# A change to a kernel

A Trainium2 kernel in raw Bass. Each change is traced through the code before it is run; then its result is given, and at the end why.

## The inputs

From the reference program:

~~~python
kernel_name = 'mk_lm_tower_d2_tok_ids512_r4_52d6c5'
~~~

The reference program's inputs, by name, type and shape:

~~~text
x: int32 [4, 1024]
mask_BS_i1_0: int32 [4, 1024]
L0_tok_tok_emb: float32 [8000, 128]
L0_tok_pos_emb: float32 [1024, 128]
L0_tok_Wq: float32 [2, 128, 128]
L0_tok_Wk: float32 [2, 128, 128]
L0_tok_Wv: float32 [2, 128, 128]
L0_tok_Wo: float32 [2, 128, 128]
L0_tok_bo: float32 [2, 128]
L0_tok_ln1_g: float32 [2, 128]
L0_tok_ln1_b: float32 [2, 128]
L0_tok_ln2_g: float32 [2, 128]
L0_tok_ln2_b: float32 [2, 128]
L0_tok_W1: float32 [2, 128, 512]
L0_tok_b1: float32 [2, 512]
L0_tok_W2: float32 [2, 512, 128]
L0_tok_b2: float32 [2, 128]
L0_attn_gamma: float32 [128]
L0_attn_beta: float32 [128]
L0_attn_w_xyz: float32 [128, 384]
L0_attn_b_xyz: float32 [384]
L0_attn_w_end: float32 [128, 128]
L0_attn_b_end: float32 [128]
L0_ffn_Wr: float32 [8, 128]
L0_ffn_W1: float32 [8, 512, 128]
L0_ffn_W2: float32 [8, 128, 512]
L1_attn_Wq: float32 [128, 128]
L1_attn_Wk: float32 [128, 64]
L1_attn_Wv: float32 [128, 64]
L1_ffn_gate_w: float32 [128, 16]
L1_ffn_gate_b: float32 [16]
L1_ffn_shared_w1: float32 [128, 192]
L1_ffn_shared_b1: float32 [192]
L1_ffn_shared_w2: float32 [96, 128]
L1_ffn_shared_b2: float32 [128]
L1_ffn_shared_act: float32 [5]
L1_ffn_expert_w1: float32 [16, 128, 192]
L1_ffn_expert_b1: float32 [16, 192]
L1_ffn_expert_w2: float32 [16, 96, 128]
L1_ffn_expert_b2: float32 [16, 128]
L1_ffn_expert_act: float32 [16, 5]
~~~

## The kernel

This version passes the check below. Parts that the changes do not touch are left out, as marked.

~~~python
from contextlib import ExitStack
import numpy as np
import concourse.bass as bass
from concourse import mybir
F32 = mybir.dt.float32
BF16 = mybir.dt.bfloat16
F32R = mybir.dt.float32r
I32 = mybir.dt.int32
ALU = mybir.AluOpType
ACT = mybir.ActivationFunctionType
AX_X = mybir.AxisListType.X
P = 128
B, T = 4, 1024
N = B * T
CH = 512
NCH = N // CH
H, HD = 8, 16
U = B * H
VOCAB = 8000
LAYERS = 2
FF = 512
FB = FF // P
# ... lines 23 to 52 left out
    before = dict(calls=0, mx=0, red=0, sc=0, items=0, qk=0, chain=0, init=0, oev=0, stores=0, z=0, rest_v=0, rest_p=0, rest_n=0)
# ... lines 54 to 91 left out
def at(n, step=1):
    return (n + CREDIT) * step
def build(nc, A):
    with ExitStack() as ctx:
# ... lines 96 to 111 left out
        z_scr = [scratch(f"z_scr{x}", (U, HD, T)) for x in range(4)]
        g0_scr = scratch("g0_scr", (N // P, E0, P))
        g1_scr = scratch("g1_scr", (N // P, E1, P))
        xT = sb("xT", [P, N])
# ... lines 116 to 139 left out
        w_e1 = sb("w_e1", [P, E0, FF])
        w_e2 = sb("w_e2", [P, E0, FB, P])
# ... lines 142 to 147 left out
            def take(shape, dt=F32, parts=P):
                n = int(np.prod(shape))
                words = n if dt in (F32, I32) else (n + 1) // 2
                v = work[0:parts, used[0]:used[0] + words]
                used[0] += words
                assert used[0] <= WORK, used[0]
                if dt != F32:
                    v = v.bitcast(dt)
                if len(shape) == 2:
                    v = v.rearrange("p (a b) -> p a b", a=shape[0])
                if len(shape) == 3:
                    v = v.rearrange("p (a b c) -> p a b c", a=shape[0], b=shape[1])
                return v
            return take
        bank = ctx.enter_context(nc.psum_tensor("bank", [P, 8, CH], F32))
        s_const = sem("const_ready")
        s_w = sem("weights_in")
        s_wl = sem("layer_weights_in")
# ... lines 166 to 168 left out
        s_settled = sem("settled")
# ... lines 170 to 173 left out
        def settled(eng):
            eng.sem_inc(s_settled, 1)
# ... lines 176 to 190 left out
        take = area()
# ... lines 192 to 205 left out
        def em_sp(sp):
            sp.dma_start(em_tok, A["x"].rearrange("b (t p) -> (b t) p", p=P)).then_inc(EM["tok"], 16)
            sp.dma_start(em_pos, A["pos"].rearrange("(t p) d -> p t d", p=P)).then_inc(EM["pos"], 16)
            sp.dma_start(em_mi, A["mask"].partition_broadcast(P)).then_inc(EM["mask"], 16)
        def em_sp_mask(sp):
# ... lines 211 to 215 left out
            sp.wait_ge(EM["mask_out"], at(B * H, 16))
        def em_pool(pool):
            pool.wait_ge(EM["idx"], at(1))
            def body(b, p):
                settled(pool)
                pool.tensor_copy(em_cur[p], em_idx[:, bass.ds(b * TB, TB)]).then_inc(EM["cur"], 1)
                pool.wait_ge(EM["cur"], at(b + 1))
                settled(pool)
                for t in range(TB):
                    g, n = t % 4, b * TB + t
                    pool.wait_ge(EM["posed"], at(n + 1 - 4))
                    settled(pool)
                    pool.indirect_dma_start(out=em_row[g], out_offset=None, in_=A["tok"],
                                            in_offset=bass.IndirectOffsetOnAxis(ap=em_cur[p][:, t:t + 1], axis=0),
# ... lines 230 to 241 left out
        def em_dve(v):
# ... lines 243 to 245 left out
            v.tensor_scalar(em_neg, em_f, 0.0, float(VOCAB), ALU.is_lt, ALU.mult).then_inc(EM["idx_f"], 1)
            v.wait_ge(EM["idx_f"], at(2))
            v.tensor_tensor(em_f, em_f, em_neg, ALU.add).then_inc(EM["idx_f"], 1)
# ... lines 249 to 254 left out
            for b in range(B):
# ... lines 256 to 258 left out
            for b in range(B):
                for x in range(3):
                    v.tensor_scalar(em_mr[b][0:1, x, :], mask_f[0:1, b, :], -MASK_PARTS[x], MASK_PARTS[x],
                                    ALU.mult, ALU.add).then_inc(EM["mask_rows"], 1)
            v.wait_ge(EM["pos"], at(1, 16))
            def body(b, p):
                for t in range(TB):
# ... lines 266 to 268 left out
                    v.tensor_tensor(em_sum[g], em_row[g], em_pos[:, t, :], ALU.add).then_inc(EM["posed"], 1)
            em_batches(v, body)
        def em_act(act):
            def body(b, p):
                for t in range(TB):
                    g, n = t % 4, b * TB + t
                    act.wait_ge(EM["turned"], at(n + 1))
                    act.activation(xT[:, bass.ds(n * P, P)], bank[:, g, 0:P], ACT.Copy).then_inc(EM["copied"], 1)
            em_batches(act, body)
        take = area()
# ... lines 279 to 283 left out
        LN_NAMES = ["mean", "cent", "sq", "var", "log", "rstd", "vr", "vrr", "newton", "raw", "norm", "done"]
        def ln_pe(pe, S, base, src):
            for c in range(NCH):
                if c >= 4:
                    pe.wait_ge(S["cent"], at(base + c + 1 - 4))
                pe.matmul(bank[:, c % 4, :], mean_w[:, :], src[:, c * CH:(c + 1) * CH],
                          start=True, stop=True).then_inc(S["mean"], 1)
            for c in range(NCH):
                pe.wait_ge(S["sq"], at(base + c + 1))
                if c >= 4:
                    pe.wait_ge(S["vr"], at(base + c + 1 - 4))
                pe.matmul(bank[:, 4 + c % 4, :], mean_w[:, :], ln_sq[:, c % 4, :],
                          start=True, stop=True).then_inc(S["var"], 1)
        def ln_pool(pool, S, base):
            for c in range(NCH):
                t = ln_t[:, c, :]
                pool.wait_ge(S["vr"], at(base + c + 1))
                pool.tensor_tensor(t, t, ln_r[:, c, :], ALU.mult).then_inc(S["vrr"], 1)
                pool.wait_ge(S["vrr"], at(base + c + 1))
                settled(pool)
                pool.tensor_scalar(t, t, -0.5, 1.5, ALU.mult, ALU.add).then_inc(S["newton"], 1)
        def ln_dve(v, S, base, src, gained=False):
            def norm(c):
                v.wait_ge(S["newton"], at(base + c + 1))
                v.wait_ge(S["raw"], at(base + c + 1))
                out = ln_n[:, c, :] if gained else hT[:, c * CH:(c + 1) * CH]
                v.tensor_tensor(out, ln_n[:, c, :], ln_t[:, c, :], ALU.mult).then_inc(S["norm"], 1)
            for c in range(NCH):
                v.wait_ge(S["mean"], at(base + c + 1))
                v.tensor_tensor(ln_c[:, c, :], src[:, c * CH:(c + 1) * CH], bank[:, c % 4, :],
                                ALU.subtract).then_inc(S["cent"], 1)
            for c in range(NCH):
                v.wait_ge(S["rstd"], at(base + c + 1))
                v.scalar_tensor_tensor(out=ln_t[:, c, :], in0=bank[:, 4 + c % 4, :], scalar=EPS,
                                       in1=ln_r[:, c, :], op0=ALU.add, op1=ALU.mult).then_inc(S["vr"], 1)
                v.tensor_tensor(ln_n[:, c, :], ln_c[:, c, :], ln_r[:, c, :], ALU.mult).then_inc(S["raw"], 1)
# ... lines 320 to 326 stand in the diff
                               bias=gain[1], scale=gain[0]).then_inc(S["done"], 1)
            settled(act)
            act.preload_act_table_set("natural_log_exp_and_others")
            for c in range(NCH):
                act.wait_ge(S["cent"], at(base + c + 1))
                if c >= 4:
                    act.wait_ge(S["var"], at(base + c + 1 - 4))
                act.activation(ln_sq[:, c % 4, :], ln_c[:, c, :], ACT.Square).then_inc(S["sq"], 1)
            for c in range(NCH):
                act.wait_ge(S["var"], at(base + c + 1))
                act.activation(ln_r[:, c, :], bank[:, 4 + c % 4, :], ACT.Ln,
# ... lines 338 to 343 stand in the diff
                for c in range(NCH - 3, NCH):
                    apply(c)
        def qkv_buffers(g):
            take = area()
            r = dict()
# ... lines 349 to 353 left out
            r["v"] = [take([H, 12, HD]) for _ in range(2)]
# ... lines 355 to 359 left out
        QK_NAMES = ["h", "h_used", "mm", "evac", "two", "q", "chain", "pads"]
# ... lines 361 to 366 left out
        def batch_no(g, l, b):
            return (g["before"]["calls"] + l) * B + b
        def pairs(eng, body):
            with eng.Fori(0, B // 2 - 1) as i:
                for p in range(2):
                    body(i, p, True)
            for p in range(2):
                body(B // 2 - 1, p, p == 0)
        def wait_stored(eng, S, l, g, i, p):
            eng.wait_ge(S[f"stored{p}"], at(g["before"]["stores"] + (l * (B // 2) + i) * g["stores"], 16))
        def qkv_pool(pool, S, l, g):
            R = QB[g["mode"]]
            def prepare(i, p):
# ... lines 380 to 382 left out
                settled(pool)
                main = pool.tensor_scalar(R["h"][:, p, g["pad"]:g["pad"] + T], hT[:, bass.ds(b * T, T)], 1.0,
                                          None, ALU.mult)
# ... lines 386 to 389 left out
                pool.tensor_copy(R["h"][:, p, 0:g["pad"]],
                                 hT[:, bass.ds(b * T, 1)].broadcast_to([P, g["pad"]])).then_inc(S["h"], 1)
                pool.tensor_copy(R["h"][:, p, g["pad"] + T:g["nk"]],
                                 hT[:, bass.ds(b * T + T - 1, 1)].broadcast_to([P, g["nk"] - g["pad"] - T])
                                 ).then_inc(S["h"], 1)
            def body(i, p, more):
                if more:
                    prepare(i + p, 1 - p)
                for n, (kind, c, w) in enumerate(qkv_items(g)[:n_qk(g)]):
                    parts = R["qp" if kind == "q" else "kp"][p]
                    c0 = c + (g["pad"] if kind == "k" else 0)
                    pool.wait_ge(S["two"], at(g["before"]["qk"] + (l * B + 2 * i + p) * n_qk(g) + n + 1))
                    pool.tensor_tensor(parts[:, 2, c0:c0 + w], R["f"][:, n % 3, 0:w], parts[:, 1, c0:c0 + w],
# ... lines 403 to 405 left out
        def qkv_pe(pe, S, l, g, wq, wk, wv, wq2=None, wk2=None, bv=None):
            R = QB[g["mode"]]
            items = qkv_items(g)
            def body(i, p, more):
                b = 2 * i + p
                for n, (kind, c, w) in enumerate(items):
                    s = 2 * (n % 3)
                    m = g["before"]["items"] + (l * B + b) * len(items) + n
# ... lines 414 to 416 left out
                    if kind == "v":
                        for t in range(4):
                            hs = R["h"][:, p, (c + t) * g["qt"]:(c + t) * g["qt"] + P]
                            last = pe.matmul(bank[:, s, t * P:(t + 1) * P], hs, wv,
                                             start=True, stop=bv is None)
                            if bv is not None:
                                last = pe.matmul(bank[:, s, t * P:(t + 1) * P], ones_row[:, :], bv,
                                                 start=False, stop=True)
                    else:
                        x = hT[:, bass.ds(b * T + c, w)]
                        last = pe.matmul(bank[:, s, 0:w], wq if kind == "q" else wk, x,
                                         start=True, stop=True)
                        if wq2 is not None:
                            last = pe.matmul(bank[:, s + 1, 0:w], wq2 if kind == "q" else wk2,
                                             x, start=True, stop=True)
                    last.then_inc(S["mm"], 1)
                pe.wait_ge(S["mm"], at(m + 1))
                pe.sem_inc(S["h_used"], 1)
            pairs(pe, body)
        def qkv_act(act, S, l, g, bq=0.0, bk=0.0):
            R = QB[g["mode"]]
            items = qkv_items(g)
            def body(i, p, more):
                b = 2 * i + p
                for n, (kind, c, w) in enumerate(items):
                    s = n % 3
                    m = g["before"]["items"] + (l * B + b) * len(items) + n
                    act.wait_ge(S["mm"], at(m + 1))
# ... lines 445 to 450 left out
                    else:
                        act.wait_ge(S["q"], at(g["before"]["qk"] + (l * B + b) * n_qk(g) + (n + 1 - 3 if n >= 3 else 0)))
# ... lines 453 to 458 left out
        def qkv_dve(v, S, l, g):
# ... lines 460 to 467 left out
            def body(i, p, more):
                b = 2 * i + p
                count = [0]
                base = g["before"]["chain"] + (l * B + b) * g["links"]
                def link(ins):
                    ins.then_inc(S["chain"], 1)
                    count[0] += 1
                    v.wait_ge(S["chain"], at(base + count[0]))
                wait_stored(v, S, l, g, i, p)
                for n, (kind, c, w) in enumerate(items[:n_qk(g)]):
                    s = n % 3
                    f = R["f"][:, s, 0:w]
                    parts = R["qp" if kind == "q" else "kp"][p]
                    c0 = c + (g["pad"] if kind == "k" else 0)
                    v.wait_ge(S["evac"], at(g["before"]["items"] + (l * B + b) * len(items) + n + 1))
# ... lines 483 to 493 left out
                    v.tensor_copy(parts[:, 1, c0:c0 + w], f).then_inc(S["two"], 1)
            pairs(v, body)
        def qkv_sp(sp, S, l, g):
            R = QB[g["mode"]]
            items = qkv_items(g)
            if g["mode"] == "causal":
                sp.dma_start(R["cos"], A["cos"].rearrange("a p t -> p a t")).then_inc(S["rope"], 16)
                sp.dma_start(R["sin"], A["sin"].rearrange("a p t -> p a t")).then_inc(S["rope"], 16)
# ... lines 502 to 519 left out
            for p in range(2):
                wait_stored(sp, S, l, g, B // 2, p)
# ... lines 522 to 552 left out
        def scrambled(scr):
            return scr.rearrange("u d t -> u (d t)").rearrange("u (s h r) -> u s h r", s=8, h=HD)
# ... lines 555 to 584 left out
        def attn_sp(sp, S, l, g):
            R = AB[g["mode"]]
            def load(i, j, start=False):
                u, s = g["slots"] * i + j, slot_sem(S, "load", j)
                rows = g["score_rows"]
# ... lines 590 to 593 left out
                sp.dma_start(R["q"][0:STACK, j, :],
                             q_stack[bass.ds(u, 1), :, 0:g["nq"]].rearrange("u r t -> (u r) t")).then_inc(s, 16)
                sp.dma_start(R["k"][0:rows, j, :],
                             k_stack[bass.ds(u, 1), 0:rows, 0:g["nk"]].rearrange("u r t -> (u r) t")).then_inc(s, 16)
                sp.dma_start(R["vc"][:, j, :, :].rearrange("p t d -> p (t d)"),
                             v_flat[bass.ds(u, 1), :, 0:g["nt"] * HD].rearrange("u p x -> (u p) x")).then_inc(s, 16)
# ... lines 600 to 605 left out
            def store(i, j):
                u, s = g["slots"] * i + j, slot_sem(S, "z", j)
                sp.wait_ge(S["oev"], at(g["before"]["oev"] + (l * U + u + 1) * g["evacs"]))
                for x in g["z_parts"]:
# ... lines 610 to 613 left out
                    else:
                        sp.dma_start(z_scr[x][bass.ds(u, 1), :, :].rearrange("u d t -> (u d) t"), z).then_inc(s, 16)
# ... lines 616 to 637 left out
        def attn_pool(pool, S, l, g):
# ... lines 639 to 649 left out
            def values(i, j, fresh=False):
# ... lines 651 to 667 left out
                link(2, pool.tensor_tensor(R["vt"], v, vb[:, :, 0:HD], ALU.subtract))
                link(3, pool.tensor_copy(vb[:, :, HD:2 * HD], R["vt"]))
                link(4, pool.tensor_tensor(vb[:, :, 2 * HD:3 * HD], R["vt"], vb[:, :, HD:2 * HD], ALU.subtract))
                link(5, pool.tensor_copy(vr[:, :, 0:HD], vb[:, :, 0:HD]))
                pool.tensor_copy(vr[:, :, HD:2 * HD], R["vt"]).then_inc(S["vpad"], 1)
# ... lines 673 to 819 left out
        def attn_act(act, S, l, g):
            R = AB[g["mode"]]
            ring = 3 if g["mode"] == "window" else 4
            settled(act)
            act.preload_act_table(ACT.Exp)
            def exp(i, j, t):
# ... lines 826 to 835 left out
                act.activation(o, x, ACT.Exp, scale=SCALE).then_inc(S["exp"], 1)
# ... lines 837 to 861 left out
        def attn_dve(v, S, l, g):
# ... lines 863 to 884 left out
            def split(i, j):
# ... lines 886 to 889 left out
                if g["late"]:
                    v.tensor_scalar(rest, mt, -1.0, None, ALU.mult).then_inc(S["red"], 1)
                    return
                part = [R["ap"][0:g["nt"], j % 4, x, 0:g["qt"]] for x in range(3)]
                v.tensor_scalar(part[0], mt, -1.0, None, ALU.mult).then_inc(S["chain"], 1)
                v.wait_ge(S["chain"], at(3 * u + 1))
                v.scalar_tensor_tensor(out=rest, in0=mt, scalar=-1.0, in1=part[0], op0=ALU.mult,
# ... lines 897 to 920 left out
            for j in range(2):
                for s in range(len(MS)):
                    maximum(0, j, s)
                if j == 0 or not g["late"]:
                    split(0, j)
# ... lines 926 to 1000 stand in the diff
                                           op1=ALU.add).then_inc(S["x"], 1)
# ... lines 1002 to 1020 stand in the diff
        def ffn_pe(pe, S, l):
            def up(c, g):
                for k in range(FB):
                    pe.wait_ge(S["act"], at((l * NCH + c) * FB + k + 1 - 4))
                    pe.matmul(bank[:, k, :], w_tok1[:, k * P:(k + 1) * P], hT[:, bass.ds(c * CH, CH)],
                              start=True, stop=True).then_inc(S["up"], 1)
# ... lines 1027 to 1034 left out
            with pe.Fori(0, NCH // 2 - 1) as i:
# ... lines 1036 to 1042 left out
        def ffn_act(act, S, l):
            with act.Fori(0, NCH // 2) as i:
# ... lines 1045 to 1051 left out
        def ffn_dve(v, S, l):
            with v.Fori(0, NCH // 2) as i:
                for g in range(2):
                    v.wait_ge(S["down"], at(l * NCH + 2 * i + g + 1))
                    x = xT[:, bass.ds((2 * i + g) * CH, CH)]
                    v.scalar_tensor_tensor(out=x, in0=bank[:, 4 + g, :], scalar=vec_tok[:, 5:6], in1=x,
                                           op0=ALU.add, op1=ALU.add).then_inc(S["x"], 1)
        NT_ = N // P
        take = area()
# ... lines 1061 to 1064 left out
        GA_NAMES = ["mm", "lg", "turn", "tok", "chain", "shift", "exp", "gates", "rows", "copied"]
# ... lines 1066 to 1068 left out
        def gate_pe(pe, S, E, wr):
            with pe.Fori(0, NCH // 2) as i:
                for g in range(2):
                    n = 2 * i + g
                    pe.wait_ge(S["lg"], at(n + 1 - 2))
                    pe.matmul(bank[0:E, g, :], wr, hT[:, bass.ds(n * CH, CH)], start=True, stop=True
                              ).then_inc(S["mm"], 1)
                    pe.wait_ge(S["lg"], at(n + 1))
                    pe.wait_ge(S["tok"], at(n + 1 - 2))
                    settled(pe)
# ... lines 1079 to 1085 left out
            last.then_inc(S["rows"], 1)
        def gate_act(act, S, E, bias):
            with act.Fori(0, NCH // 2) as i:
                for g in range(2):
                    n = 2 * i + g
                    act.wait_ge(S["mm"], at(n + 1))
# ... lines 1092 to 1095 left out
            act.activation(key, key, ACT.Exp).then_inc(S["exp"], 1)
        def gate_dve(v, S, E):
# ... lines 1098 to 1105 left out
            def pick(one, source, top):
                link(v.tensor_reduce(top, source, AX_X, ALU.max))
                link(v.tensor_tensor(key, source, wide(top), ALU.is_equal))
                link(v.tensor_tensor(key, key, order, ALU.mult))
# ... lines 1110 to 1113 left out
            with v.Fori(0, NCH // 2) as i:
                for g in range(2):
                    n = 2 * i + g
                    v.wait_ge(S["turn"], at(n + 1))
                    v.tensor_copy(ga_buf[0][:, bass.ds(n * 4 * E, 4 * E)], bank[:, 2 + g, 0:4 * E]
# ... lines 1119 to 1121 left out
            link(v.tensor_scalar(w, first, -1.0, 1.0, ALU.mult, ALU.add))
            link(v.tensor_tensor(w, w, lt, ALU.mult))
# ... lines 1124 to 1132 left out
            v.tensor_tensor(w, key, wide(ga_m[3]), ALU.mult).then_inc(S["gates"], 1)
            v.wait_ge(S["rows"], at(1))
# ... lines 1135 to 1142 left out
        take = area()
# ... lines 1144 to 1191 left out
        def moe_dve(v, S):
            with v.Fori(0, NCH) as c:
                for e in range(E0):
# ... lines 1195 to 1198 left out
                    v.tensor_tensor(mo_t[:, e % 2, :], bank[:, 4 + e % 2, :], mo_g[:, e % 4, :],
                                    ALU.mult).then_inc(S["t"], 1)
                    v.wait_ge(S["t"], at(n + 1))
                    x = xT[:, bass.ds(c * CH, CH)]
                    v.tensor_tensor(x, x, mo_t[:, e % 2, :], ALU.add).then_inc(S["x"], 1)
# ... lines 1204 to 1207 left out
        take = area()
# ... lines 1209 to 1226 left out
        def rows(k):
# ... lines 1228 to 1249 left out
        def swi_sp(sp, S):
            for dst, src in ((sw_wg, A["sw1g"]), (sw_wu, A["sw1u"]), (sw_w2, A["sw2"]), (sw_p, A["sact"]),
                             (sw_eb[0:E2], A["sb2"])):
                sp.dma_start(dst, src).then_inc(S["w"], 16)
            sp.wait_ge(S["ones"], at(1))
            with sp.Fori(0, NCH) as c:
                sp.wait_ge(S["down"], at(c * KB))
                sp.dma_start(sw_cw[0:E1, :].rearrange("e (t q) -> e t q", t=4),
                             g1_scr[bass.ds(c * 4, 4), :, :].rearrange("t e q -> e t q")).then_inc(S["cw"], 16)
# ... lines 1259 to 1264 left out
        def swi_pool(pool, S):
            pool.memset(sw_cw[0:E2, :], 1.0).then_inc(S["ones"], 1)
            with pool.Fori(0, NCH) as c:
                for k in range(GB):
# ... lines 1269 to 1271 left out
                    pool.tensor_tensor(sw_u[:, k % 4, :], sw_u[:, k % 4, :], sw_g[:, k % 4, :],
                                       ALU.mult).then_inc(S["u"], 1)
        def swi_pe(pe, S):
            def hidden(c, k):
                m = rows(k)
                for x, (w, done, read) in enumerate(((sw_wg, S["hg"], S["gt"]), (sw_wu, S["hu"], S["ut"]))):
                    pe.wait_ge(read, over(c, k, 3))
                    pe.matmul(bank[0:m, 3 * x + k % 3, :], w[:, k * P:k * P + m],
                              hT[:, bass.ds(c * CH, CH)], start=True, stop=True).then_inc(done, 1)
# ... lines 1281 to 1301 left out
        def swi_act(act, S):
            act.wait_ge(S["prep"], at(1))
            act.activation(sw_c, sw_c, ACT.Exp, scale=-1.0).then_inc(S["prep"], 1)
            act.wait_ge(S["prep"], at(2))
            act.activation(sw_c, sw_c, ACT.Ln, bias=one_t[:, 0:1]).then_inc(S["prep"], 1)
# ... lines 1307 to 1315 left out
            def chunk(c, more):
                for k in range(KB):
# ... lines 1318 to 1324 left out
                    act.activation(sw_sg[0:m, slot(k, 2), :], sw_gg[0:m, slot(k, 4), :], ACT.Sigmoid,
                                   scale=sw_p[0:m, 2, k:k + 1]).then_inc(S["sg"], 1)
# ... lines 1327 to 1332 left out
        def swi_dve(v, S):
            raw = sw_p[:, 5:7, :]
# ... lines 1335 to 1338 left out
            v.scalar_tensor_tensor(out=sw_c, in0=raw, scalar=0.0, in1=sw_c, op0=ALU.max,
                                   op1=ALU.add).then_inc(S["prep"], 1)
            v.wait_ge(S["prep"], at(4))
            v.tensor_scalar(sw_n, sw_c, -1.0, None, ALU.mult).then_inc(S["prep"], 1)
            for x, part in enumerate((sw_n[:, 1, :], sw_c[:, 1, :], sw_p[:, 1, :])):
                v.wait_ge(S["prep"], at(5 + x))
                v.tensor_tensor(part, part, sw_p[:, 4, :], ALU.add).then_inc(S["prep"], 1)
            v.wait_ge(S["prep"], at(8))
            def clip(c, k):
                n, m = c * KB + k, rows(k)
# ... lines 1349 to 1356 left out
            def product(c, k):
                n, m = c * KB + k, rows(k)
                v.wait_ge(S["sg"], at(n + 1))
                v.scalar_tensor_tensor(out=sw_t[0:m, k % 2, :], in0=sw_sg[0:m, slot(k, 2), :],
                                       scalar=sw_p[0:m, 3, k:k + 1], in1=sw_gg[0:m, slot(k, 4), :],
                                       op0=ALU.mult, op1=ALU.mult).then_inc(S["t"], 1)
# ... lines 1363 to 1366 left out
                v.tensor_tensor(sw_o[0:m, k % 3, :], sw_t[0:m, k % 2, :], sw_u[0:m, slot(k, 4), :],
                                ALU.mult).then_inc(S["o"], 1)
            def chunk(c, more):
# ... lines 1370 to 1376 left out
                x = xT[:, bass.ds(c * CH, CH)]
                v.tensor_tensor(x, x, bank[:, 6, :], ALU.add).then_inc(S["x"], 1)
            clip(0, 0)
            clip(0, 1)
            with v.Fori(0, NCH - 1) as c:
                chunk(c, True)
            chunk(NCH - 1, False)
        take = area()
# ... lines 1385 to 1387 left out
        def fin_dve(v):
            with v.Fori(0, NCH // 2) as i:
                for g in range(2):
                    v.wait_ge(FI["turned"], at(2 * i + g + 1 - 2))
                    v.tensor_copy(fi_s[:, g, :], xT[:, bass.ds((2 * i + g) * CH, CH)]).then_inc(FI["staged"], 1)
        def fin_pe(pe):
            with pe.Fori(0, NCH // 2) as i:
# ... lines 1395 to 1400 left out
        def fin_act(act):
            with act.Fori(0, NCH // 2) as i:
# ... lines 1403 to 1406 left out
        def fin_sp(sp):
            with sp.Fori(0, NCH // 2) as i:
                for g in range(2):
                    sp.wait_ge(FI["copied"], at(2 * i + g + 1))
                    sp.dma_start(A["out"][bass.ds((2 * i + g) * CH, CH), :].rearrange("(t q) d -> q t d", q=P),
# ... lines 1412 to 1416 left out
        LN = sems("ln", LN_NAMES)
        QKV = sems("qkv", QK_NAMES, QK_DMA)
        AT = sems("attn", AT_NAMES, AT_DMA)
        OU = sems("out", OU_NAMES, OU_DMA)
# ... lines 1421 to 1428 left out
        def vt(i):
            return vec_tok[:, i:i + 1]
# ... lines 1431 to 1439 left out
        def _(sp):
            started(sp, 1)
            em_sp(sp)
            for dst, src in ((w_a0, A["a0_w"]), (vec_a0, A["a0_v"]), (bv_a0, A["a0_bv"]), (w_a1, A["a1_w"]),
                             (wr0, A["wr0"]), (wr1, A["wr1"]), (br1, A["br1"])):
# ... lines 1445 to 1452 stand in the diff
                    shape = "o p a b -> (o p) a b" if len(dst.shape) == 3 else "o p a -> (o p) a"
                    s = src[bass.ds(l, 1)]
                    sp.dma_start(dst[:], s.rearrange(shape)).then_inc(s_wl, 16)
                phase_end(sp, "ln1", l)
                qkv_sp(sp, QKV, l, win)
# ... lines 1458 to 1460 left out
                out_sp(sp, OU, l, parts=False)
                phase_end(sp, "out", l)
                phase_end(sp, "ln2", l)
                phase_end(sp, "ffn", l)
            phase_end(sp, "ln3")
            phase_end(sp, "res")
# ... lines 1467 to 1472 stand in the diff
            phase_end(sp, "out0")
            phase_end(sp, "ln5")
            gate_sp(sp, G0, E0, g0_scr)
            phase_end(sp, "gate0")
            moe_sp(sp, MO)
# ... lines 1478 to 1483 left out
            out_sp(sp, OU, LAYERS + 1, scramble=True)
# ... lines 1485 to 1492 left out
        def _(pool):
# ... lines 1494 to 1507 left out
            def keep(m, pattern, base, mult):
                return pool.affine_select(out=m, in_=m, compare_op=ALU.is_ge, fill=OUTSIDE, base=base,
                                          pattern=pattern, channel_multiplier=mult)
# ... lines 1511 to 1516 left out
            link(pool.affine_select(out=ident[:, :], in_=ident[:, :], compare_op=ALU.not_equal, fill=1.0,
                                    base=0, pattern=[[-1, P]], channel_multiplier=1))
            link(pool.affine_select(out=identb[:, :], in_=identb[:, :], compare_op=ALU.not_equal, fill=1.0,
                                    base=0, pattern=[[-1, P]], channel_multiplier=1))
            pool.sem_inc(s_const, 1)
            em_pool(pool)
            for j in range(SLOTS):
                for x in (2, 3):
                    pool.tensor_scalar(vr_all[:, j, :, x * HD:(x + 1) * HD],
                                       mean_w[:, :].rearrange("p (t d) -> p t d", d=HD), 0.0, float(x - 2),
                                       ALU.mult, ALU.add)
# ... lines 1528 to 1534 left out
            with pool.Fori(0, LAYERS) as l:
                ln_pool(pool, LN, l * (2 * NCH))
# ... lines 1537 to 1541 left out
                out_pool(pool, OU, l, parts=False)
                phase_end(pool, "out", l)
                ln_pool(pool, LN, l * (2 * NCH) + NCH)
                phase_end(pool, "ln2", l)
                phase_end(pool, "ffn", l)
            ln_pool(pool, LN, ln_at(4))
            phase_end(pool, "ln3")
            phase_end(pool, "res")
            ln_pool(pool, LN, ln_at(5))
# ... lines 1551 to 1555 left out
            out_pool(pool, OU, LAYERS)
            phase_end(pool, "out0")
            ln_pool(pool, LN, ln_at(6))
# ... lines 1559 to 1561 left out
            ln_pool(pool, LN, ln_at(7))
# ... lines 1563 to 1567 left out
            out_pool(pool, OU, LAYERS + 1)
            phase_end(pool, "out1")
            ln_pool(pool, LN, ln_at(8))
            phase_end(pool, "ln7")
            phase_end(pool, "gate1")
            swi_pool(pool, SW)
            phase_end(pool, "swi")
        @block.tensor
        def _(pe):
            started(pe, 2)
            pe.wait_ge(s_const, 2)
# ... lines 1579 to 1586 stand in the diff
                phase_end(pe, "qkv", l)
                attn_pe(pe, AT, l, win)
                phase_end(pe, "attn", l)
                out_pe(pe, OU, l, w_tok[:, 3, :])
                phase_end(pe, "out", l)
                ln_pe(pe, LN, l * (2 * NCH) + NCH, xT)
# ... lines 1593 to 1599 stand in the diff
            ln_pe(pe, LN, ln_at(5), hT)
            phase_end(pe, "ln4")
            qkv_pe(pe, QKV, 0, full, w_a0[:, 0, :], w_a0[:, 1, :], w_a0[:, 2, :], bv=bv_a0[:, :])
            phase_end(pe, "qkv0")
            attn_pe(pe, AT, 0, full)
            phase_end(pe, "attn0")
            out_pe(pe, OU, LAYERS, w_a0[:, 3, :])
            phase_end(pe, "out0")
            ln_pe(pe, LN, ln_at(6), xT)
# ... lines 1609 to 1614 stand in the diff
            phase_end(pe, "ln6")
            qkv_pe(pe, QKV, 0, causal, w_a1[:, 0, :], w_a1[:, 2, :], w_a1[:, 4, :],
                   wq2=w_a1[:, 1, :], wk2=w_a1[:, 3, :])
            phase_end(pe, "qkv1")
            attn_pe(pe, AT, 0, causal)
            phase_end(pe, "attn1")
            phase_end(pe, "out1")
            ln_pe(pe, LN, ln_at(8), xT)
# ... lines 1623 to 1629 left out
        def _(v):
# ... lines 1631 to 1633 left out
            with v.Fori(0, LAYERS) as l:
                ln_dve(v, LN, l * (2 * NCH), xT, gained=True)
                phase_end(v, "ln1", l)
                qkv_dve(v, QKV, l, win)
                phase_end(v, "qkv", l)
                attn_dve(v, AT, l, win)
                phase_end(v, "attn", l)
                out_dve(v, OU, l, vt(4), parts=False)
                phase_end(v, "out", l)
                ln_dve(v, LN, l * (2 * NCH) + NCH, xT, gained=True)
# ... lines 1644 to 1650 stand in the diff
                x = xT[:, bass.ds(c * CH, CH)]
                v.tensor_tensor(x, x, hT[:, bass.ds(c * CH, CH)], ALU.add).then_inc(RE["x"], 1)
            v.wait_ge(RE["x"], at(NCH))
            phase_end(v, "res")
            ln_dve(v, LN, ln_at(5), hT, gained=True)
# ... lines 1656 to 1660 left out
            out_dve(v, OU, LAYERS, va(4))
            phase_end(v, "out0")
            ln_dve(v, LN, ln_at(6), xT)
# ... lines 1664 to 1668 left out
            ln_dve(v, LN, ln_at(7), xT)
# ... lines 1670 to 1674 left out
            out_dve(v, OU, LAYERS + 1, None, project=False)
            phase_end(v, "out1")
            ln_dve(v, LN, ln_at(8), xT)
# ... lines 1678 to 1682 left out
            fin_dve(v)
        @block.scalar
        def _(act):
            started(act, 4)
            em_act(act)
# ... lines 1688 to 1694 stand in the diff
                attn_act(act, AT, l, win)
                phase_end(act, "attn", l)
                out_act(act, OU, l, parts=False)
                phase_end(act, "out", l)
                ln_act(act, LN, l * (2 * NCH) + NCH, (vt(2), vt(3)))
# ... lines 1700 to 1706 stand in the diff
            ln_act(act, LN, ln_at(5), (va(0), va(1)))
            phase_end(act, "ln4")
            qkv_act(act, QKV, 0, full, bq=va(2), bk=va(3))
            phase_end(act, "qkv0")
            attn_act(act, AT, 0, full)
            phase_end(act, "attn0")
            out_act(act, OU, LAYERS)
            phase_end(act, "out0")
            ln_act(act, LN, ln_at(6), None)
# ... lines 1716 to 1720 left out
            ln_act(act, LN, ln_at(7), None)
# ... lines 1722 to 1726 left out
            out_act(act, OU, LAYERS + 1)
            phase_end(act, "out1")
            ln_act(act, LN, ln_at(8), None)
# ... lines 1730 to 1747 left out
def kernel(**inputs):
# ... lines 1749 to 1754 left out
    def blocks(rows):
        short = -len(rows) % P
        rows = np.concatenate([rows, np.zeros((short, rows.shape[1]), rows.dtype)])
        return rows.reshape(-1, P, rows.shape[1]).transpose(1, 0, 2)
# ... lines 1759 to 1761 left out
    twice = np.concatenate([np.arange(HD) + HD * (h // 2) for h in range(H)])
    twice_swap = np.concatenate([(np.arange(HD) ^ 1) + HD * (h // 2) for h in range(H)])
# ... lines 1764 to 1771 left out
    arrays = {
# ... lines 1773 to 1775 left out
        "tok_w2": x[t + "W2"].reshape(LAYERS, FB, P, P).transpose(0, 2, 1, 3),
        "tok_v": pack(x[t + "ln1_g"], x[t + "ln1_b"], x[t + "ln2_g"], x[t + "ln2_b"], x[t + "bo"], x[t + "b2"]),
        "tok_b1": x[t + "b1"].reshape(LAYERS, FB, P).transpose(0, 2, 1),
# ... lines 1779 to 1785 left out
        "e1": x[f + "W1"].transpose(2, 0, 1),
        "e2": x[f + "W2"].reshape(E0, P, FB, P).transpose(3, 0, 2, 1),
# ... lines 1788 to 1803 left out
    return r.results[0]["out"].reshape(B, T, P)
~~~

## The check

Each version is built for the chip and then run in the instruction-level simulator with its race detector on. The run must end, and the outputs must be finite and agree with the reference within bounds. A version can fail by a data race, a semaphore race, a deadlock, NaN or inf, wrong values, a read of memory that it has not written, or a refusal by the build. The simulator fills memory that was never written with NaN and refuses most reads of bytes that still belong to an earlier tile.

## Change 1, to the kernel above

~~~diff
--- before.py
+++ after.py
@@ -320,7 +320,7 @@
                 if c:
                     norm(c - 1)
             norm(NCH - 1)
-        def ln_act(act, S, base, gain):
+        def ln_act(act, S, base, gain, weights=None):
             def apply(c):
                 act.wait_ge(S["norm"], at(base + c + 1))
                 act.activation(hT[:, c * CH:(c + 1) * CH], ln_n[:, c, :], ACT.Identity,
@@ -338,6 +338,9 @@
                                bias=eps_t[:, 0:1]).then_inc(S["log"], 1)
                 act.wait_ge(S["log"], at(base + c + 1))
                 act.activation(ln_r[:, c, :], ln_r[:, c, :], ACT.Exp, scale=-0.5).then_inc(S["rstd"], 1)
+                if c == 3 and weights is not None:
+                    act.wait_ge(s_wl, weights)
+                    settled(act)
                 if gain is not None and c >= 3:
                     apply(c - 3)
             if gain is not None:
@@ -926,75 +929,80 @@
             rest_of(0, 0, 0)
             rest_of(0, 0, 1)
             walk(v, g, body)
+        OR = 4
         take = area()
-        ou_n = take([2, CH])
-        ou_n1 = take([2, CH])
-        ou_n2 = take([2, CH])
-        ou_d = take([2, CH])
-        ou_z = take([2, CH])
-        ou_r = take([2, CH])
-        ou_t = take([2, CH])
+        ou_n = take([OR, CH])
+        ou_n1 = take([OR, CH])
+        ou_n2 = take([OR, CH])
+        ou_d = take([OR, CH])
+        ou_z = take([OR, CH])
+        ou_r = take([OR, CH])
+        ou_t = take([OR, CH])
         OU_NAMES = ["n1", "n2", "log", "rec", "dr", "newton", "raw", "z", "mm", "x"]
-        OU_DMA = ["in0", "in1"]
-        def out_loads(l, b, parts):
-            if parts:
-                return 2 * LAYERS * B + 4 * ((l - LAYERS) * B + b)
-            return 2 * (l * B + b)
+        OU_DMA = ["in0", "in1", "in2", "in3"]
+        def out_in(S, l, c, parts):
+            uses = NCH // OR
+            before = 2 * uses * (LAYERS if parts else l) + (4 * uses * (l - LAYERS) if parts else 0)
+            return S[f"in{c % OR}"], at(before + (4 if parts else 2) * (c // OR + 1), 16)
         def out_sp(sp, S, l, scramble=False, parts=True):
-            with sp.Fori(0, B) as b:
-                for g in range(2):
-                    n = l * NCH + 2 * b + g
-                    sp.wait_ge(S["z"], at(n + 1 - 2))
-                    for buf, src in ((ou_d, z_scr[3]), (ou_n, z_scr[0]), (ou_n1, z_scr[1]), (ou_n2, z_scr[2]))[
-                            0:4 if parts else 2]:
-                        if scramble:
-                            rows = scrambled(src).rearrange("u s h r -> u (s h) r").rearrange(
-                                "(b k m) p r -> b m p k r", k=H // 2, m=2)
-                            sp.dma_start(buf[:, g, :].rearrange("p (k r) -> p k r", r=P),
-                                         rows[bass.ds(b, 1), g, :, :, :].rearrange("b p k r -> (b p) k r")
-                                         ).then_inc(S["in0"] if g == 0 else S["in1"], 16)
-                            continue
-                        sp.dma_start(buf[:, g, :], src[bass.ds(b * H, H), :, g * CH:(g + 1) * CH].rearrange(
-                            "u d t -> (u d) t")).then_inc(S["in0"] if g == 0 else S["in1"], 16)
+            for c in range(NCH):
+                b, g, s = c // 2, c % 2, S[f"in{c % OR}"]
+                if c >= OR:
+                    sp.wait_ge(S["z"], at(l * NCH + c + 1 - OR))
+                for buf, src in ((ou_d, z_scr[3]), (ou_n, z_scr[0]), (ou_n1, z_scr[1]), (ou_n2, z_scr[2]))[
+                        0:4 if parts else 2]:
+                    if scramble:
+                        rows = scrambled(src).rearrange("u s h r -> u (s h) r").rearrange(
+                            "(b k m) p r -> b m p k r", k=H // 2, m=2)
+                        sp.dma_start(buf[:, c % OR, :].rearrange("p (k r) -> p k r", r=P), rows[b, g, :, :, :]
+                                     ).then_inc(s, 16)
+                    else:
+                        sp.dma_start(buf[:, c % OR, :], src[b * H:(b + 1) * H, :, g * CH:(g + 1) * CH].rearrange(
+                            "u d t -> (u d) t")).then_inc(s, 16)
         def out_act(act, S, l, parts=True):
             settled(act)
             act.preload_act_table_set("natural_log_exp_and_others")
-            with act.Fori(0, B) as b:
-                for g in range(2):
-                    n = l * NCH + 2 * b + g
-                    act.wait_ge(S["in0"] if g == 0 else S["in1"], at(out_loads(l, b + 1, parts), 16))
-                    act.wait_ge(S["z"], at(n + 1 - 2))
-                    act.activation(ou_r[:, g, :], ou_d[:, g, :], ACT.Ln).then_inc(S["log"], 1)
-                    act.wait_ge(S["log"], at(n + 1))
-                    act.activation(ou_r[:, g, :], ou_r[:, g, :], ACT.Exp, scale=-1.0).then_inc(S["rec"], 1)
+            for c in range(NCH):
+                n, g = l * NCH + c, c % OR
+                act.wait_ge(*out_in(S, l, c, parts))
+                if c >= OR:
+                    act.wait_ge(S["z"], at(n + 1 - OR))
+                act.activation(ou_r[:, g, :], ou_d[:, g, :], ACT.Ln).then_inc(S["log"], 1)
+                act.wait_ge(S["log"], at(n + 1))
+                act.activation(ou_r[:, g, :], ou_r[:, g, :], ACT.Exp, scale=-1.0).then_inc(S["rec"], 1)
         def out_pool(pool, S, l, parts=True):
-            with pool.Fori(0, B) as b:
-                for g in range(2):
-                    n = l * NCH + 2 * b + g
-                    if parts:
-                        pool.wait_ge(S["in0"] if g == 0 else S["in1"], at(out_loads(l, b + 1, parts), 16))
-                        pool.tensor_tensor(ou_n[:, g, :], ou_n[:, g, :], ou_n1[:, g, :], ALU.add).then_inc(S["n1"], 1)
-                    pool.wait_ge(S["rec"], at(n + 1))
-                    pool.wait_ge(S["z"], at(n + 1 - 2))
-                    pool.tensor_tensor(ou_t[:, g, :], ou_d[:, g, :], ou_r[:, g, :], ALU.mult).then_inc(S["dr"], 1)
-                    pool.wait_ge(S["dr"], at(n + 1))
-                    settled(pool)
-                    pool.tensor_scalar(ou_t[:, g, :], ou_t[:, g, :], -1.0, 2.0, ALU.mult, ALU.add
-                                       ).then_inc(S["newton"], 1)
+            for c in range(NCH):
+                n, g = l * NCH + c, c % OR
+                if parts:
+                    pool.wait_ge(*out_in(S, l, c, parts))
+                    pool.tensor_tensor(ou_n[:, g, :], ou_n[:, g, :], ou_n1[:, g, :], ALU.add).then_inc(S["n1"], 1)
+                pool.wait_ge(S["rec"], at(n + 1))
+                if c >= OR:
+                    pool.wait_ge(S["z"], at(n + 1 - OR))
+                pool.tensor_tensor(ou_t[:, g, :], ou_d[:, g, :], ou_r[:, g, :], ALU.mult).then_inc(S["dr"], 1)
+                pool.wait_ge(S["dr"], at(n + 1))
+                settled(pool)
+                pool.tensor_scalar(ou_t[:, g, :], ou_t[:, g, :], -1.0, 2.0, ALU.mult, ALU.add
+                                   ).then_inc(S["newton"], 1)
         def out_dve(v, S, l, bias, project=True, parts=True):
-            def z(n, g):
+            def raw(c):
+                n, g = l * NCH + c, c % OR
                 if parts:
                     v.wait_ge(S["n1"], at(n + 1 - LAYERS * NCH))
                     v.tensor_tensor(ou_n[:, g, :], ou_n[:, g, :], ou_n2[:, g, :], ALU.add).then_inc(S["n2"], 1)
                     v.wait_ge(S["n2"], at(n + 1 - LAYERS * NCH))
                 v.wait_ge(S["rec"], at(n + 1))
-                v.wait_ge(S["mm"], at(n + 1 - 2))
+                if c >= OR:
+                    v.wait_ge(S["mm"], at(n + 1 - OR))
                 v.tensor_tensor(ou_z[:, g, :], ou_n[:, g, :], ou_r[:, g, :], ALU.mult).then_inc(S["raw"], 1)
+            def z(c):
+                n, g = l * NCH + c, c % OR
                 v.wait_ge(S["raw"], at(n + 1))
                 v.wait_ge(S["newton"], at(n + 1))
                 v.tensor_tensor(ou_z[:, g, :], ou_z[:, g, :], ou_t[:, g, :], ALU.mult).then_inc(S["z"], 1)
-            def add(n, g, c):
-                x = xT[:, bass.ds(c * CH, CH)]
+            def add(c):
+                n, g = l * NCH + c, c % OR
+                x = xT[:, c * CH:(c + 1) * CH]
                 if project:
                     v.wait_ge(S["mm"], at(n + 1))
                     v.scalar_tensor_tensor(out=x, in0=bank[:, g, :], scalar=bias, in1=x, op0=ALU.add,
@@ -1002,19 +1010,20 @@
                 else:
                     v.wait_ge(S["z"], at(n + 1))
                     v.tensor_tensor(x, x, ou_z[:, g, :], ALU.add).then_inc(S["mm"], 1)
-            with v.Fori(0, B) as b:
-                n = l * NCH + 2 * b
-                z(n, 0)
-                z(n + 1, 1)
-                add(n, 0, 2 * b)
-                add(n + 1, 1, 2 * b + 1)
+            for c in range(NCH + 3):
+                if c >= 3:
+                    add(c - 3)
+                if c < NCH:
+                    raw(c)
+                if 1 <= c <= NCH:
+                    z(c - 1)
         def out_pe(pe, S, l, wo):
-            with pe.Fori(0, B) as b:
-                for g in range(2):
-                    n = l * NCH + 2 * b + g
-                    pe.wait_ge(S["z"], at(n + 1))
-                    pe.wait_ge(S["x"], at(n + 1 - 2))
-                    pe.matmul(bank[:, g, :], wo, ou_z[:, g, :], start=True, stop=True).then_inc(S["mm"], 1)
+            for c in range(NCH):
+                n, g = l * NCH + c, c % OR
+                pe.wait_ge(S["z"], at(n + 1))
+                if c >= OR:
+                    pe.wait_ge(S["x"], at(n + 1 - OR))
+                pe.matmul(bank[:, g, :], wo, ou_z[:, g, :], start=True, stop=True).then_inc(S["mm"], 1)
         take = area()
         ff_r = take([2, FB, CH])
         FF_NAMES = ["up", "act", "down", "x"]
@@ -1445,8 +1454,6 @@
                 sp.dma_start(dst[:], src).then_inc(s_w, 16)
             em_sp_mask(sp)
             phase_end(sp, "em")
-            for dst, src in ((w_e1, A["e1"]), (w_e2, A["e2"])):
-                sp.dma_start(dst[:], src).then_inc(s_w, 16)
             with sp.Fori(0, LAYERS) as l:
                 for dst, src in ((w_tok, A["tok_w"]), (w_tok1, A["tok_w1"]), (w_tok2, A["tok_w2"]),
                                  (vec_tok, A["tok_v"]), (b1_tok, A["tok_b1"])):
@@ -1467,6 +1474,8 @@
             phase_end(sp, "ln4")
             qkv_sp(sp, QKV, 0, full)
             phase_end(sp, "qkv0")
+            for dst, src in ((w_e1, A["e1"]), (w_e2, A["e2"])):
+                sp.dma_start(dst[:], src).then_inc(s_w, 16)
             attn_sp(sp, AT, 0, full)
             phase_end(sp, "attn0")
             out_sp(sp, OU, LAYERS)
@@ -1579,8 +1588,6 @@
             em_pe(pe)
             phase_end(pe, "em")
             with pe.Fori(0, LAYERS) as l:
-                pe.wait_ge(s_wl, (l + 1) * 5 * 16)
-                settled(pe)
                 ln_pe(pe, LN, l * (2 * NCH), xT)
                 phase_end(pe, "ln1", l)
                 qkv_pe(pe, QKV, l, win, w_tok[:, 0, :], w_tok[:, 1, :], w_tok[:, 2, :])
@@ -1593,7 +1600,7 @@
                 phase_end(pe, "ln2", l)
                 ffn_pe(pe, FT, l)
                 phase_end(pe, "ffn", l)
-            pe.wait_ge(s_w, 16 * 9)
+            pe.wait_ge(s_w, 16 * 7)
             ln_pe(pe, LN, ln_at(4), xT)
             phase_end(pe, "ln3")
             phase_end(pe, "res")
@@ -1609,6 +1616,7 @@
             phase_end(pe, "ln5")
             gate_pe(pe, G0, E0, wr0[:, :])
             phase_end(pe, "gate0")
+            pe.wait_ge(s_w, 16 * 9)
             moe_pe(pe, MO)
             phase_end(pe, "moe")
             ln_pe(pe, LN, ln_at(7), xT)
@@ -1644,7 +1652,7 @@
                 phase_end(v, "ln2", l)
                 ffn_dve(v, FT, l)
                 phase_end(v, "ffn", l)
-            v.wait_ge(s_w, 16 * 9)
+            v.wait_ge(s_w, 16 * 7)
             ln_dve(v, LN, ln_at(4), xT)
             phase_end(v, "ln3")
             with v.Fori(0, NCH) as c:
@@ -1688,7 +1696,7 @@
             phase_end(act, "em")
             with act.Fori(0, LAYERS) as l:
                 act.wait_ge(s_wl, (l + 1) * 5 * 16)
-                ln_act(act, LN, l * (2 * NCH), (vt(0), vt(1)))
+                ln_act(act, LN, l * (2 * NCH), (vt(0), vt(1)), weights=(l + 1) * 5 * 16)
                 phase_end(act, "ln1", l)
                 qkv_act(act, QKV, l, win)
                 phase_end(act, "qkv", l)
@@ -1700,7 +1708,7 @@
                 phase_end(act, "ln2", l)
                 ffn_act(act, FT, l)
                 phase_end(act, "ffn", l)
-            act.wait_ge(s_w, 16 * 9)
+            act.wait_ge(s_w, 16 * 7)
             ln_act(act, LN, ln_at(4), None)
             phase_end(act, "ln3")
             phase_end(act, "res")
~~~

### Trace

1. Hunks, in order.
 - `ln_act` gains `weights=None`. At `c == 3` it waits on `s_wl` and calls `settled`.
 - The out stage: `OR = 4`, seven buffers go from `[2, CH]` to `[4, CH]`, DMA semaphores `in0..in3`, `out_in` replaces `out_loads`, Fori loops over batches become Python loops over 8 chunks, and PSUM banks 0-3 replace 0-1.
 - `out_dve` is split into `raw`, `z`, `add` over `range(NCH + 3)`.
 - SP: the `w_e1`/`w_e2` loads move from after "em" to after "qkv0".
 - PE: the `s_wl` wait at the layer head goes; the wait after the layers becomes `16 * 7`; a `16 * 9` wait stands before `moe_pe`.
 - DVE and ACT: `16 * 9` becomes `16 * 7`. ACT passes `weights`.

2. Layer weights. Does PE still read `w_tok` after the DMAs land? ACT keeps `act.wait_ge(s_wl, (l + 1) * 5 * 16)` at the layer head, so the new wait inside `ln_act` repeats the same value: 80 for l=0, 160 for l=1. With gain, every `apply` stands after it, and `apply` increments `done`. `w_tok` is first read in `qkv_pe`, after `phase_end(pe, "ln1", l)`, and that matmul also needs hT, which ACT writes in `apply`. The wait lines at 414-416 and `phase_end` are left out. PE cannot read hT correctly without following ACT, however, so the chain DMA, `s_wl`, ACT, PE exists. `ln_pe` itself uses only `mean_w`, `xT` and `ln_sq`. SP issues the five loads without waiting on ln1, so the wait makes no cycle.

3. Could the new `settled(act)` disturb a count? One `settled(pe)` per layer went and one on ACT came. No printed line waits on `s_settled`; lines 166-173 are partly left out. Nothing printed is broken by it.

4. `s_w`. The first seven DMAs are `w_a0, vec_a0, bv_a0, w_a1, wr0, wr1, br1`: 7*16 = 112. Can 112 be met by a mixture with `w_e1`/`w_e2`? Those two are issued after SP passes "ln3", "res", "ln4" and "qkv0", while PE, DVE and ACT take the 112 wait before `phase_end(..., "ln3")`. The later increments therefore follow all three waits, so 112 means exactly the seven. PE's 144 before `moe_pe` needs all nine. The experts' weights are matmul operands; the printed DVE code in `moe_dve` reads `bank`, `mo_g`, `mo_t` and `xT` only. `w_e1` and `w_e2` are separate `sb` tensors, so a late load overwrites no work area.

5. Space. Seven buffers of 4*512 fp32 words make 14336 words. The LN stage indexes `ln_c`, `ln_r`, `ln_t`, `ln_n` by c to 7 and `ln_sq` by 4: 36*512 = 18432 words. If those come from the same `take` (lines 279-283 left out), WORK already covers more than the new sum.

6. Counts of `in{s}`. Two chunks per slot per call, so `uses = 2`.
 - parts=False: 2 DMAs per chunk. l=0 gives c=0: 2, c=4: 4. l=1 gives before=4, then 6 and 8. Total after the layers: 8.
 - parts=True: l=2 has before=8, giving 12 and 16; l=3 has before=8+8=16, giving 20 and 24. SP issues 4 per chunk.
 
 All agree. Can a later DMA fill an earlier wait? The second group on a slot is issued after `sp.wait_ge(S["z"], at(l*8 + c + 1 - 4))`. For c=4 that is z of chunk 0, which follows the waits of ACT (through rec) and Pool (through newton). Both full counts are consumed first. This matches the Trainium skill's DMA page, which asks for one semaphore per in-flight slot and for the full increment.
 
 The credit for `in2`/`in3` is expected to come from `sems(..., OU_DMA)`, whose body is left out; the list itself is extended.

7. Slot reuse, c=4 onto slot 0.
 - `ou_d`: readers are Ln(0) and dr(0). z(0) waits `newton`, which follows dr, which follows rec. Closed.
 - `ou_n`, `ou_n1`, `ou_n2`: Pool's add gives `n1`, DVE waits for it, then `n2`, then `raw`; z(0) waits `raw`. Closed. With parts=False, `ou_n` reaches DVE through `rec`, which ACT gives after the `in` wait.
 - `ou_r`: Ln(4) waits z(0), after raw(0) and dr(0).
 - `ou_t`: dr(4) waits z(0), its last reader.
 - `ou_z`: raw(4) waits `mm` at n-3, matmul(0) complete; without project it is add(0) complete.
 - bank 0: matmul(4) waits `x` of add(0). The PSUM page's rule that two engines may not meet on a bank and quadrant holds, since DVE's read of a bank ends before PE writes that bank again.
 
 For c<4 the former waits are gone; the first use in a call follows the preceding phase's end, needed already because these buffers share the work area.

8. Does the DVE order deadlock?
 - c=0: raw(0). c=1: raw(1), z(0). c=2: raw(2), z(1). c=3: add(0) needs matmul(0), whose z(0) was issued at c=1; then raw(3), z(2).
 - c=4: add(1) needs z(1), issued at c=2. raw(4) needs rec(4), whose load and Ln need z(0) only, and mm(0), already seen.
 - c=7: add(4) needs z(4), issued at c=5, and matmul(4) needs x(0). raw(7) needs z(3) through the load, issued at c=4.
 - c=8: add(5), z(7). c=9: add(6). c=10: add(7).
 
 No wait refers to something DVE issues later. For out1, `add` waits z and increments `mm`, so mm(4) precedes raw(8)'s nonexistent need, and raw(4) needs add(0), issued at c=3.

9. Is `raw` ambiguous, since raw(c) is issued before z(c-1) waits for count c? All increments above the credit come from one strict-FIFO engine, so count c means raw(0..c-1). Reading its own output needs a semaphore per the VectorE page, and `v.wait_ge(S["raw"], at(n + 1))` supplies it.

10. Access patterns. `rows[b, g, :, :, :]` leaves p k r = [128, 4, 128]; the destination is `"p (k r) -> p k r"` with r=128, k=4. Equal. The plain case is 8*16 = 128 rows of 512 columns, as before. `wo` matmul: 512 fp32 output columns, one bank each. In `add`, static `xT` slices cover c*512. `l` remains a loop value only inside semaphore sums for layers, and `uses * l` is a plain product like `l * NCH`.

11. Two more semaphores are allocated; the total cannot be formed from printed lines. Four chunks of loads are issued up front, at most 16 DMAs; SP itself meets no wait during that issue.

12. Weighing. No fault was followed to its end. The riskiest new access is PE's `w_tok` read without its own `s_wl` wait, closed by `act.wait_ge(s_wl, (l + 1) * 5 * 16)` ahead of every `apply`. Next is slot reload, closed by SP's `z` wait. What remains is left-out `phase_end` and semaphore setup. The forecast is that the version passes.

Verdict before the run: it passes the check (chance of passing: 84 in 100).

### Result

The version passed the check.

## Why change 1 passed

A near version deadlocked:

~~~text
DeadlockException: Deadlock detected!
simulate(): machine quiescent with 38 timeline(s) still parked — deadlock:
  Core 0: DVE waits for SP, SP waits for PL, PL waits for DVE.
  The program has branches, so an instruction said to be still to come may never run.
  Core 0: DVE is stuck at I-11781 (EventSemaphore, just before kernel.py:313): weights_in (Sem101) is 112 and must be >= 144. SP I-1042 (DMACopy, kernel.py:1478) wo
~~~

From that version to this one:

~~~diff
--- before.py
+++ after.py
@@ -1653,5 +1653,5 @@
                 ffn_dve(v, FT, l)
                 phase_end(v, "ffn", l)
-            v.wait_ge(s_w, 16 * 9)
+            v.wait_ge(s_w, 16 * 7)
             ln_dve(v, LN, ln_at(4), xT)
             phase_end(v, "ln3")
@@ -1709,5 +1709,5 @@
                 ffn_act(act, FT, l)
                 phase_end(act, "ffn", l)
-            act.wait_ge(s_w, 16 * 9)
+            act.wait_ge(s_w, 16 * 7)
             ln_act(act, LN, ln_at(4), None)
             phase_end(act, "ln3")
~~~

The change moves the `w_e1`/`w_e2` loads on SP from before the layers to after `phase_end(sp, "qkv0")`. The place most likely to break is any engine that still asks for all nine increments of `s_w` before SP can get that far.

At the `ln3` stage only the seven early loads have been issued, so `s_w` stands at 7*16 = 112. The lines that keep it right are `v.wait_ge(s_w, 16 * 7)` on DVE and `act.wait_ge(s_w, 16 * 7)` on ACT, with the same value on PE; PE's `pe.wait_ge(s_w, 16 * 9)` stands before `moe_pe`, after the loads.

The near version kept `16 * 9` on DVE and ACT. Its message shows the DVE wait directly: "weights_in (Sem101) is 112 and must be >= 144". It does not name ACT, and it is cut off just after naming SP's I-1042 DMACopy at kernel.py:1478, which is the `sp.dma_start` of the moved loads. The cycle is DVE waits for SP, SP waits for PL, PL waits for DVE. Pool needs DVE's `S["vr"]` in `ln_pool`; SP's wait on Pool is likely in `phase_end`, whose body is left out.

The deciding rule comes from code and message: a wait must not need an increment that its own engine's later work must release.

On a chip. No chip run of this version is shown, and a pass in the simulator leaves that open.

The trace in hindsight. The forecast was right. Step 4 decided it: seven DMAs give 112, and the loads that raise it to 144 follow SP's "ln3", "res", "ln4" and "qkv0". It argued that 112 cannot be a mixture; it did not say that a wait of 144 there would hang, which the near version shows.

Steps 2, 3, 4, 5, 6, 7 and 11 rested partly on left-out lines: `phase_end`, any unprinted wait on `s_settled`, the LN buffers' allocation, `sems` and its credit, and the semaphore total. The pass settles, for the build and simulator, the doubts about space, semaphore total and `in2`/`in3` credit.

To carry over. When a DMA load is moved later on its issuing queue, recount every wait on its semaphore on every engine: each wait that the new issue point stands behind, directly or through other engines, must ask only for the increments issued by then, and each engine that reads the moved data must still be ordered after its completion, by asking for the full count as here or by following another engine that has waited for it.
